# A change to a kernel

A Trainium2 kernel in raw Bass. Each change is traced through the code before it is run; then its result is given, and at the end why.

## The inputs

From the reference program:

~~~python
kernel_name = 'mk_adj_ffn_d1_adj_r2_d910b6'
~~~

The reference program's inputs, by name, type and shape:

~~~text
x: float32 [64, 128, 128]
adj: float32 [64, 128, 128]
L0_gnn_Wv: float32 [128, 128]
L0_gnn_bv: float32 [128]
L0_gnn_Wk: float32 [128, 128]
L0_gnn_bk: float32 [128]
L0_gnn_Wq: float32 [128, 128]
L0_gnn_bq: float32 [128]
L0_gnn_Wo: float32 [128, 128]
L0_gnn_bo: float32 [128]
L0_ffn_Wr: float32 [128, 8]
L0_ffn_br: float32 [8]
L0_ffn_W1: float32 [8, 128, 256]
L0_ffn_b1: float32 [8, 256]
L0_ffn_W2: float32 [8, 256, 128]
L0_ffn_b2: float32 [8, 128]
L0_ffn_gamma: float32 [128]
L0_ffn_beta: float32 [128]
~~~

## The kernel

This version passes the check below. Parts that the changes do not touch are left out, as marked.

~~~python
from contextlib import ExitStack
import concourse.bass as bass
from concourse import mybir
F32 = mybir.dt.float32
I32 = mybir.dt.int32
U32 = mybir.dt.uint32
ALU = mybir.AluOpType
ACT = mybir.ActivationFunctionType
AX = mybir.AxisListType
P = 128
G = 4
TOP = 2
NEG = 9000000000000000.0
LN_EPS = 1e-5
RSQRT_MAGIC = float(0x5F3759DF)
NEWTONS = 3
CHAIN1 = 4
CHAIN2 = 4 + 3 * NEWTONS
STORE_LAG = 5
WARM = (9, 6, 5, 2, 1, 1)
CAPACITY_FACTOR = 1.25
def wait(engine, semaphore, value):
    if not isinstance(value, int) or value > 0:
        engine.wait_ge(semaphore, value)
def is_last(i, n):
    return isinstance(i, int) and i == n - 1
def after(engine, semaphore, i, value=1):
    if not isinstance(i, int):
        engine.wait_ge(semaphore, value)
def run_steps(engine, body, first, loop_from, loop_to, end):
    for s in range(first, loop_from):
        body(0, s)
    with engine.Fori(loop_from // 2, loop_to // 2) as i:
        body(i, 0)
        body(i, 1)
    for s in range(loop_to, end):
        body(0, s)
def build(nc, x, adj, Wv, bv, Wk, bk, Wq, bq, Wo, bo, Wr, br, W1, b1, W2, b2, gamma, beta, out):
    GRAPHS, NODES, D = x.shape
    E, _, FF = W1.shape
    FC = FF // P
    GROUPS = GRAPHS // G
    GD = G * D
    W1C = FF + FC
    CAPACITY = float(-(-GRAPHS * NODES * CAPACITY_FACTOR // E))
    assert NODES == P and D == P and FF % P == 0 and GRAPHS % (2 * G) == 0
    def live(g):
        return not isinstance(g, int) or 0 <= g < GROUPS
    def chained(s):
        return live(s + 2) or live(s - 3)
    def ln_columns(s):
        return 0 if live(s + 2) else G, 2 * G if live(s - 3) else G
    GUESSES = sum(chained(s) for s in range(-3, GROUPS + 5))
    bias2_dram = nc.dram_tensor("bias2_scratch", (GRAPHS, D), F32).ap()
    ctx = ExitStack()
    with ctx:
        def sb(name, shape, dt=F32):
            return ctx.enter_context(nc.sbuf_tensor(name, shape, dt))
        def bank(name):
            return ctx.enter_context(nc.psum_tensor(name, [P, GD], F32))
        def sem(name):
            return ctx.enter_context(nc.semaphore(name))
        x_res = sb("x_res", [P, GRAPHS * D])
        xl_res = sb("xl_res", [P, GRAPHS * D])
# ... lines 65 to 69 left out
        wq_sb, wk_sb, wv_sb, wo_sb = (sb(n, [P, D]) for n in ("wq_sb", "wk_sb", "wv_sb", "wo_sb"))
# ... lines 71 to 76 left out
        NROWS = 3 + E * FC
# ... lines 78 to 85 left out
        kT = sb("kT", [P, GD])
# ... lines 87 to 92 left out
        rel = sb("rel", [P, GD])
        xl = sb("xl", [P, 2, GD])
        neg_max = sb("neg_max", [P, 2, G])
        den = sb("den", [P, 2, G])
# ... lines 97 to 122 left out
        neg_mr = sb("neg_mr", [P, 2, G])
        b_p, b_t, b_s, b_y, b_q, b_k, b_v, b_w = (bank("bank_" + n) for n in "ptsyqkvw")
        h_banks, y_banks = (b_q, b_k, b_p, b_y), (b_v, b_w, b_s, b_t)
        x_in = [sem(f"x_in{n}") for n in range(2)]
        adj_in = [sem(f"adj_in{n}") for n in range(2)]
# ... lines 128 to 135 left out
        xn_ready, xnT_in_psum, xnT_ready = sem("xn_ready"), sem("xnT_in_psum"), sem("xnT_ready")
        q_in_psum, k_in_psum, v_in_psum = sem("q_in_psum"), sem("k_in_psum"), sem("v_in_psum")
        q_ready, k_ready, v_ready = sem("q_ready"), sem("k_ready"), sem("v_ready")
        vw_in_psum, vw_ready = sem("vw_in_psum"), sem("vw_ready")
        scores_in_psum, scores_masked = sem("scores_in_psum"), sem("scores_masked")
# ... lines 141 to 144 left out
        rden_ready, y_in_psum, rel_ready, x1_ready = (
            sem("rden_ready"), sem("y_in_psum"), sem("rel_ready"), sem("x1_ready"))
        xl_ready, xlT_in_psum, xlT_ready, mean_done = (
            sem("xl_ready"), sem("xlT_in_psum"), sem("xlT_ready"), sem("mean_done"))
        last_score_ready, last_xl_ready = sem("last_score_ready"), sem("last_xl_ready")
        mean_in_psum = sem("mean_in_psum")
        xl_saved = [sem(f"xl_saved{n}") for n in range(2)]
        route_pe, route_dve, route_act = sem("route_pe"), sem("route_dve"), sem("route_act")
        experts_ready = sem("experts_ready")
# ... lines 154 to 165 left out
        last_unit, last_scaled, last_final_ready = (
            sem("last_unit"), sem("last_scaled"), sem("last_final_ready"))
        def group(tensor, g):
            return tensor[:, bass.ds(g * GD, GD)]
        def graph(tensor, b):
            return tensor[:, bass.ds(b * D, D)]
        def places(engine, table, first, graphs, stride):
            at = table[0:1, bass.ds(first * TOP, graphs * TOP)]
            _, values = nc.values_load_multi_w_load_instructions(
                at, engines=[engine], min_val=0, max_val=(E - 1) * stride,
                skip_runtime_bounds_check_because="top-2 of E experts")
            return values
        def by_graph(ap):
            return ap.rearrange("p (g n) -> p g n", g=G)
        def repeat(ap, times):
            return ap.unsqueeze(1).broadcast_to([ap.shape[0], times, ap.shape[1]])
        block = ctx.enter_context(nc.Block())
        @block.sync
        def _(sp):
            x_v = x.rearrange("b n d -> n b d")
            adj_v = adj.rearrange("b n m -> n b m")
            def load_x(i):
                for n in range(2):
                    wait(sp, x_in[n], 16 * i)
                    after(sp, x_in[n], i, 16)
                    sp.dma_start(by_graph(group(x_res, 2 * i + n)),
                                 x_v[:, bass.ds((2 * i + n) * G, G), :]).then_inc(x_in[n], 16)
            def load_adj(i):
                for n in range(2):
                    g = 2 * i + n
                    wait(sp, adj_in[n], 16 * i)
                    wait(sp, neg_mask_ready, g - 1)
                    wait(sp, scores_masked, g - 1)
                    after(sp, adj_in[n], i, 16)
                    sp.dma_start(by_graph(adj_sb[:, n, :]),
                                 adj_v[:, bass.ds(g * G, G), :]).then_inc(adj_in[n], 16)
            load_x(0)
            load_adj(0)
            load_x(1)
            sp.dma_start(wo_sb[:, :], Wo).then_inc(wo_in, 16)
            sp.dma_start(bo_bc[:, :], bo.unsqueeze(0).broadcast_to([P, D])).then_inc(wo_in, 16)
            load_x(2)
            load_adj(1)
            sp.dma_start(wr_sb[:, :], Wr).then_inc(late_w_in, 16)
            sp.dma_start(br_bc[:, :], br.unsqueeze(0).broadcast_to([GRAPHS, E])).then_inc(late_w_in, 16)
            sp.dma_start(b2_sb[:, :], b2).then_inc(late_w_in, 16)
            for dst, src in ((gamma_bc, gamma), (beta_bc, beta)):
                sp.dma_start(dst[:, :], src.unsqueeze(0).broadcast_to([P, D])).then_inc(late_w_in, 16)
            with sp.Fori(2, GROUPS // 2 - 1) as i:
                load_x(i + 1)
                load_adj(i)
            load_adj(GROUPS // 2 - 1)
            sp.dma_start(w1v[:, :, 0:FF], W1.rearrange("e d f -> d e f")).then_inc(w1_in, 16)
            sp.dma_start(w2_sb[:, :].rearrange("p (e c d) -> p e c d", e=E, c=FC),
                         W2.rearrange("e (c p) d -> p e c d", p=P)).then_inc(w2_in, 16)
            sp.wait_ge(experts_ready, 1)
            sp.wait_ge(w1_in, 16)
            sp.wait_ge(cols_ready, 2)
            def pick(g, j):
                at = places(mybir.EngineType.SP, w1_at, g * G + j, 1, W1C)
                wait(sp, gelu_done, (g - 1) * G + j + 1)
                after(sp, gelu_done, g)
                for k in range(TOP):
                    sp.dma_start(w1_pick[:, j, k, :], w1_sb[:, bass.ds(at[k], W1C)]
                                 ).then_inc(w1_moved[j // (G - 1)], 16)
            bias2_v = bias2_dram.rearrange("(g b) d -> g (b d)", b=G)
            def load_bias2(g, n):
                sp.dma_start(group(b2bc, g), bias2_v[bass.ds(g, 1), :]
                             .broadcast_to([P, GD])).then_inc(bias2_in[n], 16)
            out_v = out.rearrange("b n d -> n b d")
            def store(g):
                sp.wait_ge(final_ready, g + 1)
                after(sp, final_ready, g)
                sp.dma_start(out_v[:, bass.ds(g * G, G), :],
                             by_graph(group(x_res, g))).then_inc(out_done, 16)
            def group_step(i, c):
                g = 2 * i + c
                if live(g):
                    pick(g, 0)
                if live(g + 1):
                    wait(sp, bias2_in[(c + 1) % 2], 16 * (i + c // 2))
                    after(sp, bias2_in[(c + 1) % 2], i, 16)
                    load_bias2(g + 1, (c + 1) % 2)
                if live(g - STORE_LAG):
                    store(g - STORE_LAG)
                if live(g):
                    pick(g, G - 1)
# ... lines 253 to 256 left out
            load_bias2(1, 1)
            run_steps(sp, group_step, 1, 6, GROUPS - 2, GROUPS - 1 + STORE_LAG)
            for n in (1, 0):
                lo = GRAPHS - G + n * G // 2
# ... lines 261 to 266 left out
        def _(pool):
            nc.gpsimd.memset(ident[:, :], 0.0).then_inc(zeroed, 1)
            nc.gpsimd.memset(ones[:, :], 1.0).then_inc(const_ready, 1)
            nc.gpsimd.iota(iota_e[:, :], pattern=[[1, E]], base=0, channel_multiplier=0,
                           allow_small_or_imprecise_dtypes=True).then_inc(const_ready, 1)
            pool.wait_ge(zeroed, 1)
            nc.gpsimd.affine_select(out=ident[:, :], in_=ident[:, :], compare_op=ALU.not_equal,
                                    fill=1.0, base=0, pattern=[[-1, P]],
                                    channel_multiplier=1).then_inc(ident_ready, 1)
            for dst, src in ((wq_sb, Wq), (wk_sb, Wk), (wv_sb, Wv)):
                pool.dma_start(dst[:, :], src).then_inc(qkv_w_in, 16)
            def normalise(dst, g, par, ln, ready):
                def each(ap):
                    return ap[:, par, ln * G:(ln + 1) * G].unsqueeze(2).broadcast_to([P, G, D])
                nc.gpsimd.tensor_tensor(by_graph(dst), by_graph(group(x_res, g)), each(neg_mean),
                                        ALU.add).then_inc(centred[ln], 1)
                wait(pool, centred[ln], g + 1)
                nc.gpsimd.tensor_tensor(by_graph(dst), by_graph(dst), each(rstd),
                                        ALU.mult).then_inc(ready, 1)
            def step(i, c):
                s = 2 * i + c
                g = s + 1
                if live(g):
                    wait(pool, ln_ready, g + 1)
                    wait(pool, xnT_in_psum, g - 1)
                    normalise(xn[:, (c + 1) % 2, :], g, (c + 1) % 2, 0, xn_ready)
                g = s - 1
                if live(g) and not is_last(g, GROUPS):
                    wait(pool, scores_masked, g + 1)
                    wait(pool, neg_mask_ready, g + 1)
                    nc.gpsimd.tensor_tensor(score[:, :], score[:, :], neg_mask[:, :],
                                            ALU.add).then_inc(score_ready, 1)
                if live(s):
                    pool.wait_ge(adj_in[c % 2], 16 * (i + c // 2 + 1))
                    wait(pool, score_ready, s)
                g = s - 3
                if live(g) and not is_last(g, GROUPS):
                    wait(pool, ln_ready, g + 6)
                    wait(pool, xlT_in_psum, g - 1)
                    wait(pool, xl_saved[(c + 1) % 2], 16 * (i + (c - 3) // 2))
                    normalise(xl[:, (c + 1) % 2, :], g, c % 2, 1, xl_ready)
                g = s
                if live(g):
                    nc.gpsimd.tensor_scalar(neg_mask[:, :], adj_sb[:, c % 2, :], -1.0, NEG,
                                            ALU.add, ALU.mult).then_inc(neg_mask_ready, 1)
            run_steps(pool, step, -1, 6, 14, GROUPS + 3)
            def scale(g):
                nc.gpsimd.tensor_tensor(by_graph(group(xl_res, g)), by_graph(group(xl_res, g)),
                                        repeat(gamma_bc[:, :], G), ALU.mult).then_inc(scaled, 1)
            def shift(g):
                nc.gpsimd.tensor_tensor(by_graph(group(x_res, g)), by_graph(group(x_res, g)),
                                        repeat(beta_bc[:, :], G), ALU.add).then_inc(shifted, 1)
            def add(g):
                nc.gpsimd.tensor_tensor(group(x_res, g), group(x_res, g), group(xl_res, g),
                                        ALU.add).then_inc(final_ready, 1)
            def group_step(i, c):
                g = 2 * i + c
                if live(g) and not (isinstance(g, int) and g == 0):
                    wait(pool, bias2_in[c % 2], 16 * (i + (c + 1) // 2))
                    after(pool, bias2_in[c % 2], i, 16)
                    nc.gpsimd.tensor_tensor(group(xl_res, g), group(xl_res, g), group(b2bc, g),
                                            ALU.add).then_inc(res_ready, 1)
                if live(g):
                    shift(g)
                if live(g - 3):
                    wait(pool, unit_ready, g - 2)
                    after(pool, unit_ready, g)
                    scale(g - 3)
                    wait(pool, scaled, g - 2)
                    wait(pool, shifted, g - 2)
                    add(g - 3)
            pool.wait_ge(late_w_in, 16 * 5)
            for n in range(2):
                pool.wait_ge(xl_saved[n], 16 * (GROUPS // 2))
            run_steps(pool, group_step, 0, 4, GROUPS - 2, GROUPS + 2)
        @block.scalar
        def _(act):
            nc.scalar.preload_act_table_set("natural_log_exp_and_others")
            for n, src in enumerate((bq, bk, bv)):
                act.dma_start(bias_rows[n:n + 1, :], src.unsqueeze(0)).then_inc(rows_in, 16)
            act.dma_start(bias_rows[3:NROWS, :],
                          b1.rearrange("e (c p) -> (e c) p", p=P)).then_inc(rows_in, 16)
            def relu_of(dst, src, n, ready):
                nc.scalar.activation(dst[:, :], src[:, :], ACT.Relu,
                                     bias=bias_cols[:, n:n + 1]).then_inc(ready, 1)
            def save_xl(g, par):
                act.wait_ge(xlT_in_psum, g + 1)
                nc.scalar.activation(group(xlT_res, g), b_t[:, :],
                                     ACT.Copy).then_inc(xlT_ready, 1)
                if is_last(g, GROUPS):
                    act.wait_ge(last_xl_ready, 1)
                else:
                    act.wait_ge(xl_ready, g + 1)
                act.dma_start(group(xl_res, g), xl[:, par, :]).then_inc(xl_saved[par], 16)
            def step(i, c):
                s = 2 * i + c
                g = s
                if live(g):
                    act.wait_ge(xnT_in_psum, g + 1)
                    wait(act, v_in_psum, g)
                    nc.scalar.activation(xnT[:, :], b_t[:, :], ACT.Copy).then_inc(xnT_ready, 1)
                g = s - 2
                if live(g):
                    act.wait_ge(probT_in_psum, g + 1)
                    wait(act, y_in_psum, g)
                    nc.scalar.activation(probT[:, :], b_p[:, :], ACT.Copy).then_inc(probT_ready, 1)
                if chained(s):
                    lo, hi = ln_columns(s)
                    act.wait_ge(ln_chain, CHAIN1 * (s + 2) + 2)
                    wait(act, ln_ready, s + 2)
                    nc.scalar.activation(log_var[:, lo:hi], var_eps[:, lo:hi],
                                         ACT.Ln).then_inc(log_ready, 1)
                    act.wait_ge(log_ready, s + 3)
                    nc.scalar.activation(rough[:, lo:hi], log_var[:, lo:hi], ACT.Exp,
                                         scale=-0.5).then_inc(guess_ready, 1)
                if live(s - 4):
                    save_xl(s - 4, c % 2)
                g = s
                if live(g):
                    act.wait_ge(q_in_psum, g + 1)
                    if isinstance(g, int) and g == 0:
                        act.wait_ge(cols_ready, 1)
                    wait(act, scores_in_psum, g)
                    relu_of(qT, b_q, 0, q_ready)
                g = s - 2
                if live(g):
                    act.wait_ge(y_in_psum, g + 1)
                    act.wait_ge(rden_ready, g + 1)
                    wait(act, x1_ready, g)
                    for j in range(G):
                        last = nc.scalar.activation(rel[:, j * D:(j + 1) * D],
                                                    b_y[:, j * D:(j + 1) * D], ACT.Relu,
                                                    scale=rden[:, c % 2, j:j + 1])
                    last.then_inc(rel_ready, 1)
                g = s
                if live(g):
                    act.wait_ge(k_in_psum, g + 1)
                    relu_of(kT, b_k, 1, k_ready)
                    act.wait_ge(v_in_psum, g + 1)
                    wait(act, vw_in_psum, g)
                    relu_of(vT, b_v, 2, v_ready)
                g = s - 1
                if live(g):
                    act.wait_ge(max_ready, g + 1)
                    wait(act, probT_in_psum, g)
                    wait(act, rden_ready, g - 1)
                    for j in range(G):
                        last = nc.scalar.activation(
                            prob[:, j * P:(j + 1) * P], score[:, j * P:(j + 1) * P], ACT.Exp,
                            bias=neg_max[:, (c + 1) % 2, j:j + 1],
                            accum_out=den[:, (c + 1) % 2, j:j + 1])
                    last.then_inc(prob_ready, 1)
            run_steps(act, step, -2, 6, 12, GROUPS + 3)
            act.wait_ge(route_dve, 2)
            nc.scalar.activation(rt[:, 1, :], rt[:, 0, :], ACT.Exp, bias=r1[:, 0:1],
                                 accum_out=r1[:, 1:2]).then_inc(route_act, 1)
            save_xl(GROUPS - 1, (GROUPS - 1) % 2)
            act.wait_ge(route_dve, 8)
            nc.scalar.activation(rt[:, 5, :], rt[:, 4, :], ACT.Exp, bias=r1[:, 3:4],
                                 accum_out=r1[:, 4:5]).then_inc(route_act, 1)
            act.wait_ge(route_dve, 12)
            nc.scalar.activation(r1[:, 7:8], r1[:, 6:7], ACT.Exp,
                                 scale=r1[:, 5:6]).then_inc(route_act, 1)
            nc.scalar.preload_act_table(ACT.Gelu)
            def gelu(g, j):
                b = g * G + j
                act.wait_ge(h_in_psum, b + 1)
                wait(act, e_in_psum, b - G + 1)
                for k in range(TOP):
                    for f in range(FC):
                        at = (k * FC + f) * P
                        last = nc.scalar.activation(
                            hT[:, j, at:at + P], h_banks[j][:, at:at + P], ACT.Gelu,
                            bias=w1_pick[:, j, k, FF + f:FF + f + 1])
                last.then_inc(gelu_done, 1)
            def unit(g, j, at=0, end=G - 1):
                if j == 0:
                    wait(act, ln2_ready, g + 1)
                last = nc.scalar.activation(graph(xl_res, g * G + j), graph(xl_res, g * G + j),
                                            ACT.Identity, scale=rstd[:, at, j:j + 1],
                                            bias=neg_mr[:, at, j:j + 1])
                if j == end:
                    last.then_inc(unit_ready, 1)
            def group_step(g, gelus, units):
                for j in range(G):
                    if gelus:
                        gelu(g, j)
                    if units and j >= 2:
                        unit(g - 2, 2 * j - 4)
                        unit(g - 2, 2 * j - 3)
            group_step(0, True, False)
            group_step(1, True, False)
            with act.Fori(2, GROUPS) as g:
                group_step(g, True, True)
            group_step(GROUPS, False, True)
            nc.scalar.preload_act_table_set("natural_log_exp_and_others")
            act.wait_ge(ln2_chain, CHAIN2 * (GROUPS - 1) + 2)
            nc.scalar.activation(log_var[:, 0:G], var_eps[:, 0:G], ACT.Ln).then_inc(log_ready, 1)
            act.wait_ge(log_ready, GUESSES + 1)
            nc.scalar.activation(rough[:, 0:G], log_var[:, 0:G], ACT.Exp,
                                 scale=-0.5).then_inc(guess_ready, 1)
            for j in range(G // 2):
                unit(GROUPS - 1, j, 1, G // 2 - 1)
        @block.vector
        def _(dve):
            def rsqrt_op(n, chain, base, lo, hi, dst, ready):
                v, t, y = var_eps[:, lo:hi], newton_t[:, lo:hi], newton_y[:, lo:hi]
                dve.wait_ge(chain, base + n + 1)
                if n == 0:
                    op = nc.vector.tensor_scalar(halved[:, lo:hi], v.bitcast(I32), 1, None,
                                                 ALU.logical_shift_right)
                elif n == 1:
                    op = nc.vector.tensor_scalar(guess[:, lo:hi], halved[:, lo:hi], -1.0,
                                                 RSQRT_MAGIC, ALU.mult, ALU.add)
                else:
                    r, m = divmod(n - 2, 3)
                    prev = guess[:, lo:hi].bitcast(F32) if r == 0 else y
                    if m == 0:
                        op = nc.vector.tensor_tensor(t, prev, prev, ALU.mult)
                    elif m == 1:
                        op = nc.vector.scalar_tensor_tensor(t, t, -0.5, v, ALU.mult, ALU.mult)
                    else:
                        to = dst if r == NEWTONS - 1 else y
                        op = nc.vector.scalar_tensor_tensor(to, t, 1.5, prev, ALU.add, ALU.mult)
                op.then_inc(ready if n == 1 + 3 * NEWTONS else chain, 1)
            RSQRT_OPS = 2 + 3 * NEWTONS
            def bias_columns():
                dve.wait_ge(cols_in_psum, 1)
                nc.vector.tensor_copy(bias_cols[:, :], b_t[:, 0:3]).then_inc(cols_ready, 1)
                nc.vector.tensor_copy(w1v[:, :, FF:W1C],
                                      b_t[:, 3:NROWS].rearrange("p (e c) -> p e c", e=E)
                                      ).then_inc(cols_ready, 1)
            def step(i, c):
                s = 2 * i + c
                par, odd = c % 2, (c + 1) % 2
                def x_stats(js):
                    g = s + 3
                    if live(g):
                        for j in js:
                            op = nc.vector.bn_stats(stats[:, odd, j, :], graph(x_res, g * G + j))
                            if j == G - 1:
                                op.then_inc(stats1_done, 1)
                lo, hi = ln_columns(s)
                def refine(n):
# ... lines 511 to 516 left out
                    elif n == 1:
                        dve.wait_ge(ln_chain, CHAIN1 * (s + 2) + 3)
                        nc.vector.scalar_tensor_tensor(t, t, -0.5, v, ALU.mult,
                                                       ALU.mult).then_inc(ln_chain, 1)
                    else:
                        dve.wait_ge(ln_chain, CHAIN1 * (s + 2) + 4)
                        nc.vector.scalar_tensor_tensor(rstd[:, par, lo:hi], t, 1.5, y, ALU.add,
                                                       ALU.mult).then_inc(ln_ready, 1)
                if live(s + 2):
# ... lines 526 to 529 left out
                if chained(s):
                    wait(dve, xl_ready, s - 4)
                if live(s + 3):
                    dve.wait_ge(x_in[odd], 16 * (i + (c + 3) // 2 + 1))
                g = s - 2
                if live(g):
                    wait(dve, rel_ready, g - 1)
                    dve.wait_ge(prob_ready, g + 1)
                    nc.vector.reciprocal(rden[:, par, :], den[:, par, :]).then_inc(rden_ready, 1)
                if chained(s):
                    for j in range(lo, hi):
                        op = nc.vector.bn_aggr(mv[:, par, j, :], stats[:, par, j, :])
                    op.then_inc(ln_chain, 1)
                x_stats((0,))
                if chained(s):
                    dve.wait_ge(ln_chain, CHAIN1 * (s + 2) + 1)
                    nc.vector.tensor_scalar(var_eps[:, lo:hi], mv[:, par, lo:hi, 1], LN_EPS, None,
                                            ALU.add).then_inc(ln_chain, 1)
                    nc.vector.tensor_scalar(neg_mean[:, par, lo:hi], mv[:, par, lo:hi, 0], -1.0,
                                            None, ALU.mult)
                if isinstance(s, int) and s == -1:
# ... lines 551 to 576 left out
                if is_last(s - 3, GROUPS):
                    g = s - 3
                    dve.wait_ge(ln_ready, s + 3)
                    dve.wait_ge(xlT_in_psum, g - 1)
                    dve.wait_ge(xl_saved[odd], 16 * (g // 2))
                    for j in range(G):
                        op = nc.vector.tensor_scalar(
                            xl[:, odd, j * D:(j + 1) * D], graph(x_res, g * G + j),
                            neg_mean[:, par, G + j:G + j + 1], rstd[:, par, G + j:G + j + 1],
                            ALU.add, ALU.mult)
                    op.then_inc(last_xl_ready, 1)
                    g = s - 1
                if live(g):
# ... lines 590 to 594 left out
                    nc.vector.tensor_reduce(neg_max[:, odd, :], by_graph(score[:, :]), AX.X,
                                            ALU.max, negate=True).then_inc(max_ready, 1)
                g = s - 2
                if live(g):
# ... lines 599 to 602 left out
                def mean_sums(g):
                    if is_last(g, GROUPS):
                        dve.wait_ge(mean_in_psum, 1)
                        nc.vector.tensor_copy(mean_sum[:, g * G:], b_w[:, 0:G]
                                              ).then_inc(mean_done, 1)
                    elif live(g):
                        dve.wait_ge(xlT_ready, g + 1)
                        nc.vector.tensor_reduce(mean_sum[:, bass.ds(g * G, G)],
                                                by_graph(group(xlT_res, g)),
                                                AX.X, ALU.add).then_inc(mean_done, 1)
# ... lines 613 to 623 left out
            count = [0]
            def then(op, needed=True):
                count[0] += 1
                op.then_inc(route_dve, 1)
                if needed:
                    dve.wait_ge(route_dve, count[0])
            def columns(n):
                return r1[:, n:n + 1]
# ... lines 632 to 654 left out
            def diagonal(lo):
                return vec.tensor_tensor(
                    picked_diag[:, lo:lo + TOP, :], repeat(ident[0:GRAPHS, 0:GRAPHS], TOP),
                    picked[:, lo:lo + TOP].unsqueeze(2).broadcast_to([GRAPHS, TOP, GRAPHS]),
                    ALU.mult)
# ... lines 660 to 681 left out
            def pick_places(first, graphs):
                return places(mybir.EngineType.DVE, w1_at, first, graphs, W1C)
            def pick(g, j, at):
                wait(dve, gelu_done, (g - 1) * G + j + 1)
                for k in range(TOP):
                    vec.tensor_copy(w1_pick[:, j, k, :],
                                    w1_sb[:, bass.ds(at[k], W1C)]
                                    ).then_inc(w1_picked, 1)
# ... lines 690 to 694 left out
            for n in range(2):
                dve.wait_ge(xl_saved[n], 16 * (GROUPS // 2))
            vec.tensor_tensor(group(xl_res, 0), group(xl_res, 0), b_s[:, :], ALU.add
                              ).then_inc(first_res_ready, 1)
            for j in range(1, G - 1):
                pick(0, j, at[TOP * j:])
            dve.wait_ge(experts_ready, 3)
            def z_of(g, j, k):
# ... lines 703 to 705 left out
                if k == 0:
                    dve.wait_ge(e_in_psum, b + 1)
                    if j == 0:
                        if isinstance(g, int) and g == 0:
                            dve.wait_ge(first_res_ready, 1)
                        else:
                            dve.wait_ge(res_ready, g)
                else:
                    dve.wait_ge(z0_done, b + 1)
                vec.scalar_tensor_tensor(graph(xl_res, b), by[:, at:at + D],
                                         w_bc[:, k, bass.ds(b, 1)], graph(xl_res, b),
                                         ALU.mult, ALU.add).then_inc((z0_done, z_done)[k], 1)
            def z_stats(b, j):
                vec.bn_stats(stats[:, 0, j, :], graph(xl_res, b)).then_inc(zstats_done, 1)
            def aggregate(g):
                for j in range(G):
                    op = vec.bn_aggr(mv[:, 0, j, :], stats[:, 0, j, :])
                op.then_inc(ln2_chain, 1)
            def chain_op(g, n):
# ... lines 725 to 729 left out
                elif n < RSQRT_OPS:
                    if n == RSQRT_OPS - 1:
                        wait(dve, unit_ready, g)
                    rsqrt_op(n, ln2_chain, base + 1, 0, G, rstd[:, 0, 0:G], ln2_chain)
                else:
                    dve.wait_ge(ln2_chain, base + RSQRT_OPS + 2)
                    vec.scalar_tensor_tensor(neg_mr[:, 0, :], mv[:, 0, 0:G, 0], -1.0, rstd[:, 0, 0:G],
                                             ALU.mult, ALU.mult).then_inc(ln2_ready, 1)
            def group_step(g, zs, chain, picks, ops=3):
                if picks:
                    at = pick_places((g + 1) * G + 1, G - 2)
                if chain:
                    dve.wait_ge(zstats_done, g * G)
                n = -1
                for j in range(G):
                    if picks and 0 < j < G - 1:
                        pick(g + 1, j, at[TOP * (j - 1):])
                    if zs:
                        z_of(g, j, 0)
                    if chain and j == 0:
                        aggregate(g - 1)
                    if zs and j > 0:
                        dve.wait_ge(z_done, g * G + j)
                    if chain and n <= RSQRT_OPS:
                        chain_op(g - 1, n)
                    if zs and j > 0:
                        z_stats(g * G + j - 1, j - 1)
                    if chain and n < RSQRT_OPS:
                        chain_op(g - 1, n + 1)
                    if zs:
                        z_of(g, j, 1)
                    if chain:
                        for m in range(n + 2, min(n + ops, RSQRT_OPS + 1)):
                            chain_op(g - 1, m)
                    n += ops
                if zs:
                    dve.wait_ge(z_done, g * G + G)
                if chain:
                    for n in range(n, RSQRT_OPS + 1):
                        chain_op(g - 1, n)
                if zs:
                    z_stats(g * G + G - 1, G - 1)
            group_step(0, True, False, True)
            with dve.Fori(1, GROUPS - 1) as g:
                group_step(g, True, True, True)
            g = GROUPS - 1
            group_step(g, True, True, False, 7)
            dve.wait_ge(zstats_done, GRAPHS)
            aggregate(g)
            dve.wait_ge(ln2_chain, CHAIN2 * g + 1)
            vec.tensor_scalar(var_eps[:, 0:G], mv[:, 0, 0:G, 1], LN_EPS, None,
                              ALU.add).then_inc(ln2_chain, 1)
            dve.wait_ge(guess_ready, GUESSES + 1)
            v, r, root = newton_t[:, 0:G], rough[:, 0:G], rstd[:, 1, 0:G]
            vec.tensor_tensor(v, r, r, ALU.mult).then_inc(ln2_chain, 1)
            dve.wait_ge(ln2_chain, CHAIN2 * g + 3)
            vec.scalar_tensor_tensor(v, v, -0.5, var_eps[:, 0:G], ALU.mult,
                                     ALU.mult).then_inc(ln2_chain, 1)
            dve.wait_ge(ln2_chain, CHAIN2 * g + 4)
            vec.scalar_tensor_tensor(root, v, 1.5, r, ALU.add, ALU.mult).then_inc(ln2_chain, 1)
            dve.wait_ge(ln2_chain, CHAIN2 * g + 5)
            vec.scalar_tensor_tensor(neg_mr[:, 1, :], mv[:, 0, 0:G, 0], -1.0, root,
                                     ALU.mult, ALU.mult).then_inc(ln2_ready, 1)
            dve.wait_ge(ln2_ready, GROUPS)
            for j in range(G // 2, G):
                op = vec.tensor_scalar(graph(xl_res, g * G + j), graph(xl_res, g * G + j),
                                       root[:, j:j + 1], neg_mr[:, 1, j:j + 1], ALU.mult, ALU.add)
            op.then_inc(last_unit, 1)
            for n in (1, 0):
                cut = slice((g * G + n * G // 2) * D, (g * G + (n + 1) * G // 2) * D)
                u = xl_res[:, cut].rearrange("p (g n) -> p g n", g=G // 2)
                if n == 0:
                    dve.wait_ge(unit_ready, GROUPS)
                else:
                    dve.wait_ge(last_unit, 1)
                vec.tensor_tensor(u, u, repeat(gamma_bc[:, :], G // 2), ALU.mult
                                  ).then_inc(last_scaled, 1)
                dve.wait_ge(last_scaled, 2 - n)
                dve.wait_ge(shifted, GROUPS)
                vec.tensor_tensor(x_res[:, cut], x_res[:, cut], xl_res[:, cut], ALU.add
                                  ).then_inc(last_final_ready, 1)
        @block.tensor
        def _(pe):
            def keep_busy(dst, times):
                for _ in range(times):
                    nc.tensor.matmul(dst[:, 0:2 * P], ones[:, 0:P], ones[:, 0:2 * P], start=True,
                                     stop=True)
            pe.wait_ge(const_ready, 1)
            keep_busy(b_p, WARM[0])
# ... lines 819 to 824 left out
            def transposes(dst, src, done):
                for j in range(G):
                    op = nc.tensor.transpose(dst[:, j * P:(j + 1) * P], src[:, j * P:(j + 1) * P],
                                             ident[:, :])
                op.then_inc(done, 1)
            def products(dst, left, right, done):
                for j in range(G):
                    cut = slice(j * P, (j + 1) * P)
                    op = nc.tensor.matmul(dst[:, cut], left[:, cut],
                                          right[:, cut] if right.shape[-1] == GD else right,
                                          start=True, stop=True)
                op.then_inc(done, 1)
            def step(i, c):
                s = 2 * i + c
                g = s
                if live(g):
                    pe.wait_ge(xn_ready, g + 1)
                    wait(pe, xlT_ready, g - 4)
                    transposes(b_t, xn[:, c % 2, :], xnT_in_psum)
                g = s - 1
                if live(g):
                    pe.wait_ge(q_ready, g + 1)
                    pe.wait_ge(k_ready, g + 1)
                    wait(pe, scores_masked, g)
                    products(b_s, qT, kT, scores_in_psum)
                    if isinstance(g, int) and g == 0:
                        pe.wait_ge(wo_in, 16 * 2)
                    pe.wait_ge(v_ready, g + 1)
                    wait(pe, vw_ready, g)
                    products(b_w, vT, wo_sb[:, :], vw_in_psum)
                g = s - 2
                if live(g):
                    pe.wait_ge(prob_ready, g + 1)
                    wait(pe, probT_ready, g)
                    transposes(b_p, prob, probT_in_psum)
                g = s - 4
                if live(g) and not is_last(g, GROUPS):
                    pe.wait_ge(xl_ready, g + 1)
                    if live(s):
                        wait(pe, xnT_ready, s + 1)
                    else:
                        wait(pe, xlT_ready, g)
                    transposes(b_t, xl[:, c % 2, :], xlT_in_psum)
                def project(w, dst, done, free):
                    if live(s):
                        pe.wait_ge(xnT_ready, s + 1)
                        wait(pe, free, s)
                        nc.tensor.matmul(dst[:, :], w[:, :], xnT[:, :], start=True,
                                         stop=True).then_inc(done, 1)
                project(wq_sb, b_q, q_in_psum, q_ready)
                g = s - 2
                if live(g):
                    pe.wait_ge(probT_ready, g + 1)
                    pe.wait_ge(vw_ready, g + 1)
                    wait(pe, rel_ready, g)
                    products(b_y, probT, vw[:, c % 2, :], y_in_psum)
                project(wk_sb, b_k, k_in_psum, k_ready)
                project(wv_sb, b_v, v_in_psum, v_ready)
            run_steps(pe, step, 0, 6, 16, GROUPS + 3)
            keep_busy(b_p, WARM[1])
            last_xl = xl[:, (GROUPS - 1) % 2, :]
            pe.wait_ge(last_xl_ready, 1)
            for j in range(G):
                op = nc.tensor.matmul(b_w[:, j:j + 1], last_xl[:, j * D:(j + 1) * D],
                                      ones[:, 0:1], start=True, stop=True)
            op.then_inc(mean_in_psum, 1)
            pe.wait_ge(mean_done, GROUPS)
            pe.wait_ge(late_w_in, 16 * 5)
            pe.wait_ge(const_ready, 2)
            nc.tensor.matmul(b_s[0:GRAPHS, 0:E], mean_sum[:, :], wr_sb[:, :], start=True,
                             stop=True).then_inc(route_pe, 1)
            pe.wait_ge(xlT_ready, GROUPS - 1)
            transposes(b_t, last_xl, xlT_in_psum)
            pe.wait_ge(route_dve, 4)
            nc.tensor.matmul(b_s[0:GRAPHS, E:2 * E], ones[0:GRAPHS, 0:GRAPHS], rt[:, 2, :],
                             start=True, stop=True).then_inc(route_pe, 1)
            keep_busy(b_p, WARM[2])
            def spread(dst, lo, step):
                pe.wait_ge(route_dve, step)
                nc.tensor.matmul(dst[:, 0:TOP * GRAPHS], ones[0:GRAPHS, 0:P],
                                 picked_diag[:, lo:lo + TOP, :].rearrange("b q c -> b (q c)"),
                                 start=True, stop=True).then_inc(route_pe, 1)
            spread(b_w, TOP, 14)
            keep_busy(b_p, WARM[3])
# ... lines 909 to 913 left out
            pe.wait_ge(route_dve, 22)
            nc.tensor.matmul(b_y[0:GRAPHS, 0:D], denseT[:, :], b2_sb[:, :], start=True,
                             stop=True).then_inc(route_pe, 1)
            for j in range(G):
                op = nc.tensor.matmul(b_s[:, j * D:(j + 1) * D],
                                      denseT[:, j:j + 1].broadcast_to([E, P]), b2_sb[:, :],
                                      start=True, stop=True)
            op.then_inc(first_res_in_psum, 1)
            pe.wait_ge(w2_in, 16)
            pe.wait_ge(experts_ready, 2)
            pe.wait_ge(xlT_ready, GROUPS)
            def hidden(g, j):
# ... lines 926 to 928 left out
                elif j == 0:
                    pe.wait_ge(w1_moved[0], 16 * TOP * g)
                else:
                    pe.wait_ge(w1_moved[1], 16 * TOP * (g + 1))
                wait(pe, gelu_done, b - G + 1)
                for k in range(TOP):
                    for f in range(FC):
                        at = (k * FC + f) * P
                        op = nc.tensor.matmul(h_banks[j][:, at:at + P],
                                              w1_pick[:, j, k, f * P:(f + 1) * P],
                                              graph(xlT_res, b), start=True, stop=True)
                op.then_inc(h_in_psum, 1)
            def experts(b, j, at):
                pe.wait_ge(gelu_done, b + 1)
                wait(pe, z_done, b - G + 1)
                for k in range(TOP):
                    for f in range(FC):
                        op = nc.tensor.matmul(y_banks[j][:, k * D:(k + 1) * D],
                                              hT[:, j, (k * FC + f) * P:(k * FC + f + 1) * P],
                                              w2_sb[:, bass.ds(at[k] + f * D, D)],
                                              start=(f == 0), stop=(f == FC - 1))
                op.then_inc(e_in_psum, 1)
            LAG = 2
            def group_step(g, lagging):
                first = 0 if lagging else LAG
                at = places(mybir.EngineType.PE, w2_at, g * G + first - LAG, G - first, FC * D)
                for j in range(G):
                    if not lagging and j == G - 1:
                        pe.wait_ge(experts_ready, 3)
                        pe.wait_ge(bias2_ready, 1)
                    hidden(g, j)
                    if j >= first:
                        n = TOP * (j - first)
                        if isinstance(g, int) and g == 1 and j == 0:
                            pe.wait_ge(first_res_ready, 1)
                        experts(g * G + j - LAG, (j - LAG) % G, at[n:n + TOP])
            group_step(0, False)
            group_step(1, True)
            with pe.Fori(2, GROUPS) as g:
                group_step(g, True)
            at = places(mybir.EngineType.PE, w2_at, GRAPHS - LAG, LAG, FC * D)
            for n in range(LAG):
                experts(GRAPHS - LAG + n, G - LAG + n, at[n * TOP:(n + 1) * TOP])
_INS = ["x", "adj", "L0_gnn_Wv", "L0_gnn_bv", "L0_gnn_Wk", "L0_gnn_bk", "L0_gnn_Wq", "L0_gnn_bq",
        "L0_gnn_Wo", "L0_gnn_bo", "L0_ffn_Wr", "L0_ffn_br", "L0_ffn_W1", "L0_ffn_b1", "L0_ffn_W2",
        "L0_ffn_b2", "L0_ffn_gamma", "L0_ffn_beta"]
def kernel(**inputs):
    import numpy as np
    import concourse.bacc as bacc
    from concourse.bass_utils import run_bass_kernel_spmd
    nc = bacc.Bacc("TRN2", target_bir_lowering=False, num_devices=1)
    arrays, args = {}, []
    for name in _INS:
        a = np.ascontiguousarray(inputs[name])
        arrays["in_" + name] = a
        args.append(nc.dram_tensor("in_" + name, a.shape, mybir.dt.from_np(a.dtype),
                                   kind="ExternalInput").ap())
    result = nc.dram_tensor("out_0", inputs["x"].shape, F32, kind="ExternalOutput").ap()
# ... lines 987 to 990 left out
~~~

## The check

Each version is built for the chip and then run in the instruction-level simulator with its race detector on. The run must end, and the outputs must be finite and agree with the reference within bounds. A version can fail by a data race, a semaphore race, a deadlock, NaN or inf, wrong values, a read of memory that it has not written, or a refusal by the build. The simulator fills memory that was never written with NaN and refuses most reads of bytes that still belong to an earlier tile.

## Change 1, to the kernel above

~~~diff
--- before.py
+++ after.py
@@ -190,9 +190,15 @@
                     after(sp, x_in[n], i, 16)
                     sp.dma_start(by_graph(group(x_res, 2 * i + n)),
                                  x_v[:, bass.ds((2 * i + n) * G, G), :]).then_inc(x_in[n], 16)
-            def load_adj(i):
+            def save_xl(g, n):
+                wait(sp, xl_ready, g + 1)
+                after(sp, xl_ready, g)
+                sp.dma_start(group(xl_res, g), xl[:, n, :]).then_inc(xl_saved[n], 16)
+            def load_adj(i, saving=False):
                 for n in range(2):
                     g = 2 * i + n
+                    if saving:
+                        save_xl(g - 4, n)
                     wait(sp, adj_in[n], 16 * i)
                     wait(sp, neg_mask_ready, g - 1)
                     wait(sp, scores_masked, g - 1)
@@ -213,11 +219,16 @@
                 sp.dma_start(dst[:, :], src.unsqueeze(0).broadcast_to([P, D])).then_inc(late_w_in, 16)
             with sp.Fori(2, GROUPS // 2 - 1) as i:
                 load_x(i + 1)
-                load_adj(i)
-            load_adj(GROUPS // 2 - 1)
+                load_adj(i, True)
+            load_adj(GROUPS // 2 - 1, True)
             sp.dma_start(w1v[:, :, 0:FF], W1.rearrange("e d f -> d e f")).then_inc(w1_in, 16)
             sp.dma_start(w2_sb[:, :].rearrange("p (e c d) -> p e c d", e=E, c=FC),
                          W2.rearrange("e (c p) d -> p e c d", p=P)).then_inc(w2_in, 16)
+            for n in range(2):
+                save_xl(GROUPS - 4 + n, n)
+            for n, ready, count in ((0, xl_ready, GROUPS - 1), (1, last_xl_ready, 1)):
+                sp.wait_ge(ready, count)
+                sp.dma_start(group(xl_res, GROUPS - 2 + n), xl[:, n, :]).then_inc(xl_saved[n], 16)
             sp.wait_ge(experts_ready, 1)
             sp.wait_ge(w1_in, 16)
             sp.wait_ge(cols_ready, 2)
@@ -349,15 +360,10 @@
             def relu_of(dst, src, n, ready):
                 nc.scalar.activation(dst[:, :], src[:, :], ACT.Relu,
                                      bias=bias_cols[:, n:n + 1]).then_inc(ready, 1)
-            def save_xl(g, par):
+            def keep_xlT(g):
                 act.wait_ge(xlT_in_psum, g + 1)
                 nc.scalar.activation(group(xlT_res, g), b_t[:, :],
                                      ACT.Copy).then_inc(xlT_ready, 1)
-                if is_last(g, GROUPS):
-                    act.wait_ge(last_xl_ready, 1)
-                else:
-                    act.wait_ge(xl_ready, g + 1)
-                act.dma_start(group(xl_res, g), xl[:, par, :]).then_inc(xl_saved[par], 16)
             def step(i, c):
                 s = 2 * i + c
                 g = s
@@ -380,7 +386,7 @@
                     nc.scalar.activation(rough[:, lo:hi], log_var[:, lo:hi], ACT.Exp,
                                          scale=-0.5).then_inc(guess_ready, 1)
                 if live(s - 4):
-                    save_xl(s - 4, c % 2)
+                    keep_xlT(s - 4)
                 g = s
                 if live(g):
                     act.wait_ge(q_in_psum, g + 1)
@@ -388,6 +394,8 @@
                         act.wait_ge(cols_ready, 1)
                     wait(act, scores_in_psum, g)
                     relu_of(qT, b_q, 0, q_ready)
+                    act.wait_ge(k_in_psum, g + 1)
+                    relu_of(kT, b_k, 1, k_ready)
                 g = s - 2
                 if live(g):
                     act.wait_ge(y_in_psum, g + 1)
@@ -400,8 +408,6 @@
                     last.then_inc(rel_ready, 1)
                 g = s
                 if live(g):
-                    act.wait_ge(k_in_psum, g + 1)
-                    relu_of(kT, b_k, 1, k_ready)
                     act.wait_ge(v_in_psum, g + 1)
                     wait(act, vw_in_psum, g)
                     relu_of(vT, b_v, 2, v_ready)
@@ -420,7 +426,7 @@
             act.wait_ge(route_dve, 2)
             nc.scalar.activation(rt[:, 1, :], rt[:, 0, :], ACT.Exp, bias=r1[:, 0:1],
                                  accum_out=r1[:, 1:2]).then_inc(route_act, 1)
-            save_xl(GROUPS - 1, (GROUPS - 1) % 2)
+            keep_xlT(GROUPS - 1)
             act.wait_ge(route_dve, 8)
             nc.scalar.activation(rt[:, 5, :], rt[:, 4, :], ACT.Exp, bias=r1[:, 3:4],
                                  accum_out=r1[:, 4:5]).then_inc(route_act, 1)
@@ -458,8 +464,8 @@
             group_step(1, True, False)
             with act.Fori(2, GROUPS) as g:
                 group_step(g, True, True)
+            nc.scalar.preload_act_table_set("natural_log_exp_and_others")
             group_step(GROUPS, False, True)
-            nc.scalar.preload_act_table_set("natural_log_exp_and_others")
             act.wait_ge(ln2_chain, CHAIN2 * (GROUPS - 1) + 2)
             nc.scalar.activation(log_var[:, 0:G], var_eps[:, 0:G], ACT.Ln).then_inc(log_ready, 1)
             act.wait_ge(log_ready, GUESSES + 1)
@@ -770,10 +776,10 @@
                 if zs:
                     z_stats(g * G + G - 1, G - 1)
             group_step(0, True, False, True)
-            with dve.Fori(1, GROUPS - 1) as g:
-                group_step(g, True, True, True)
+            run_steps(dve, lambda i, c: group_step(2 * i + c, True, True, True), 1, 2, GROUPS - 2,
+                      GROUPS - 1)
             g = GROUPS - 1
-            group_step(g, True, True, False, 7)
+            group_step(g, True, True, False, 5)
             dve.wait_ge(zstats_done, GRAPHS)
             aggregate(g)
             dve.wait_ge(ln2_chain, CHAIN2 * g + 1)
@@ -872,13 +878,13 @@
                         nc.tensor.matmul(dst[:, :], w[:, :], xnT[:, :], start=True,
                                          stop=True).then_inc(done, 1)
                 project(wq_sb, b_q, q_in_psum, q_ready)
+                project(wk_sb, b_k, k_in_psum, k_ready)
                 g = s - 2
                 if live(g):
                     pe.wait_ge(probT_ready, g + 1)
                     pe.wait_ge(vw_ready, g + 1)
                     wait(pe, rel_ready, g)
                     products(b_y, probT, vw[:, c % 2, :], y_in_psum)
-                project(wk_sb, b_k, k_in_psum, k_ready)
                 project(wv_sb, b_v, v_in_psum, v_ready)
             run_steps(pe, step, 0, 6, 16, GROUPS + 3)
             keep_busy(b_p, WARM[1])
~~~

### Trace

1. The hunks, in order.
   - SP gains `save_xl(g, n)`: waits `xl_ready`, DMA from `xl[:, n, :]` to `group(xl_res, g)`, +16 on `xl_saved[n]`. `load_adj` gains `saving` and calls it with `g - 4`.
   - The SP loop and `load_adj(GROUPS // 2 - 1, True)` save. After the W1/W2 loads come four more saves.
   - ACT's `save_xl` becomes `keep_xlT`: no DMA, no `xl_ready`/`last_xl_ready` wait.
   - ACT: the call is renamed; `relu_of(kT, b_k, ...)` moves ahead of the `rel` activations.
   - ACT: the natural-log preload moves before `group_step(GROUPS, False, True)`.
   - DVE: `Fori(1, GROUPS - 1)` becomes `run_steps(..., 1, 2, GROUPS - 2, GROUPS - 1)`; the last group's `ops` goes from 7 to 5.
   - PE: `project(wk_sb, b_k, ...)` moves ahead of the y products.

2. Sizes. PE runs its dynamic loop over s = 6..15 with `live(s)` true for a register, and Pool's reaches s = 13 without meeting the last group at s+1 = 14. This fits GROUPS = 16 and GRAPHS = 64, used below.

3. Is each group saved once, from the right slot? Loop i = 2: g = 4, 5 saves 0, 1 from slots 0, 1. i = 4 saves 4, 5. i = 6 saves 8, 9. `load_adj(7, True)` saves 10, 11. The next loop saves 12, 13, and the last 14 (slot 0, `xl_ready` ≥ 15) and 15 (slot 1, `last_xl_ready` ≥ 1). Pool writes `xl[:, (c + 1) % 2, :]` for g = s-3, which is slot g % 2; DVE writes group 15 to `odd`, at s = 18 slot 1. Pool skips the last group, so `xl_ready` tops out at exactly 15. Each `xl_saved[n]` ends at 16·8, which both DVE and Pool await before using `xl_res`. Complete.

4. Can a slot be overwritten while SP still reads it? Pool waits `wait(pool, xl_saved[(c + 1) % 2], 16 * (i + (c - 3) // 2))`. At s = 5 (i=0, c=5), g = 2 waits 16, save 0. At s = 10 (i=5, c=0), g = 7 waits 16·3: saves 1, 3, 5. At s = 17, g = 14 waits 16·7: saves 0..12. DVE's group 15 waits `16 * (g // 2)` = 112, saves 1..13. The write-after-read is closed. Two DMAs in flight on one semaphore would blur partial counts, a hazard the Trainium skill's DMA page describes. Save g+2 waits `xl_ready` ≥ g+3, which follows Pool's wait for save g to finish, so same-semaphore saves never overlap. Group 15 gets the same through `last_xl_ready`.

5. Does SP now block itself into a cycle? Save k sits ahead of the adjacency load of k+4.
   - Save k needs Pool's xl part at step k+3, which comes after `adj_in` for s = k+3. SP issues adj k+3 before save k. At k = 0, adj 3 came from `load_adj(1)`.
   - `load_x(i + 1)` follows save 2i-5. That save needs Pool step 2i-2, hence `ln_ready` ≥ g+6 = 2i+1, produced by DVE step 2i-2. That DVE step awaits x group 2i+1, from `load_x(i)`, already issued. DVE step 2i-1 is the first that needs `load_x(i + 1)`.
   - Pool step 2i-2 also needs `scores_masked` ≥ 2i-2, from scores of group 2i-3 at the same DVE and PE step; xn for group 2i-2 was made in Pool step 2i-3. Parts of that DVE step are unseen, but its printed waits name nothing later.
   - Pool's need for save g-2 (step 5 after k: s = k+5) comes after adj k+3's conditions, `scores_masked` ≥ k+2, produced at DVE step k+2.
   At the tail, save 12 needs Pool step 15, fed by adj 15, issued already. No cycle appears.

6. The waits removed from ACT: `xl_ready` g+1 and `last_xl_ready`. ACT now touches only `b_t` and `xlT_res` there, behind `xlT_in_psum` ≥ g+1, and PE had itself waited `xl_ready` (or `last_xl_ready`) before those transposes. ACT's later `unit` works in place on `xl_res`, gated by `ln2_ready`; DVE raises that only after awaiting both `xl_saved` totals. Ordering survives the DMA's change of queue.

7. The k reorder. PE order is now q(s), k(s), y(s-2), v(s); ACT order q relu, k relu, rel(s-2), v relu. Both agree. At s = 2: k project waits `k_ready` ≥ 2, from ACT step 1; it needs neither `probT_ready` nor `vw_ready`, which still stand before y. Is kT overwritten under the scores matmuls? `wait(act, scores_in_psum, g)` stands before the q relu and thus before the k relu. `xnT` remains protected by ACT's `wait(act, v_in_psum, g)`, since v is last of the three. `b_k` is its own bank and its rewrite waits `k_ready`, so no two engines meet in it. `cols_ready` at g = 0 still precedes both relus. Harmless.

8. The table move. `group_step(GROUPS, False, True)` runs only units for group 14, all `ACT.Identity`. The Trainium skill's ScalarE page says cheap functions, identity among them, sit in every set as filler, so the natural-log set serves. All gelu calls come before it.

9. DVE loop coverage: `body(0, 1)` gives g = 1; Fori 1..6 gives 2..13; the tail gives g = 14. This equals the old range 1..14. For int g = 1, `chain_op(0, ...)` gets g = 0, where `wait(dve, unit_ready, 0)` is dropped, equivalent to waiting for zero. `pick(2, j, ...)` waits `gelu_done` ≥ 4+j+1 as before. `places` is emitted more often, with four values each; group 0 already used int arguments. Lines 725 to 729 and 703 to 705 are unseen, and nothing is rested on them.

10. Does `ops=5` run every chain op once? RSQRT_OPS = 11. j=0, n=-1: -1, 0, then m in 1..3. j=1, n=4: 4, 5, then 6..8. j=2, n=9: 9, 10, then 11. j=3, n=14: none; the trailing range from 19 is empty. Ops -1..11 appear once in order, so `ln2_chain` still gains 13 per group with the aggregate. Op 10 waits `unit_ready` ≥ 14, ACT's units of group 13 after `gelu(15, 3)`. That needs hidden 63 and experts 59; PE's earlier experts 60 wait `z_done` ≥ 57, group 14. Nothing there needs DVE's group 15, and the wait now comes later than it did. No hang.

11. Weighing. No fault was followed to a failure. The riskiest new access is SP's read of `xl` and write of `xl_res` inside the adjacency loop; Pool's `wait(pool, xl_saved[(c + 1) % 2], ...)` closes the overwrite, and adj k+3 being issued before save k closes the deadlock. Remaining doubt lies in the unseen lines of DVE's step and chain. The forecast is a pass.

Verdict before the run: it passes the check (chance of passing: 90 in 100).

### Result

The version passed the check.

## Why change 1 passed

A near version deadlocked:

~~~text
DeadlockException: Deadlock detected!
simulate(): machine quiescent with 5 timeline(s) still parked — deadlock:
  Core 0: SP waits for PL, PL waits for SP.
  The program has branches, so an instruction said to be still to come may never run.
  Core 0: SP is stuck at I-140 (EventSemaphore, just before kernel.py:207): xl_ready (Sem146) is 1 and must be >= 2. PL I-731 (TensorTensor, kernel.py:296) would add 1, but comes 2 instructions after I-728, where PL is stuck; 7 more instructions would add to it.
[cut]
~~~

From that version to this one:

~~~diff
--- before.py
+++ after.py
@@ -191,7 +191,13 @@
                     sp.dma_start(by_graph(group(x_res, 2 * i + n)),
                                  x_v[:, bass.ds((2 * i + n) * G, G), :]).then_inc(x_in[n], 16)
-            def load_adj(i):
+            def save_xl(g, n):
+                wait(sp, xl_ready, g + 1)
+                after(sp, xl_ready, g)
+                sp.dma_start(group(xl_res, g), xl[:, n, :]).then_inc(xl_saved[n], 16)
+            def load_adj(i, saving=False):
                 for n in range(2):
                     g = 2 * i + n
+                    if saving:
+                        save_xl(g - 4, n)
                     wait(sp, adj_in[n], 16 * i)
                     wait(sp, neg_mask_ready, g - 1)
@@ -200,10 +206,4 @@
                     sp.dma_start(by_graph(adj_sb[:, n, :]),
                                  adj_v[:, bass.ds(g * G, G), :]).then_inc(adj_in[n], 16)
-            def save_xl(i):
-                for n in range(2):
-                    g = 2 * i + n
-                    wait(sp, xl_ready, g + 1)
-                    after(sp, xl_ready, i)
-                    sp.dma_start(group(xl_res, g), xl[:, n, :]).then_inc(xl_saved[n], 16)
             load_x(0)
             load_adj(0)
@@ -220,12 +220,11 @@
             with sp.Fori(2, GROUPS // 2 - 1) as i:
                 load_x(i + 1)
-                save_xl(i - 2)
-                load_adj(i)
-            save_xl(GROUPS // 2 - 3)
-            load_adj(GROUPS // 2 - 1)
+                load_adj(i, True)
+            load_adj(GROUPS // 2 - 1, True)
             sp.dma_start(w1v[:, :, 0:FF], W1.rearrange("e d f -> d e f")).then_inc(w1_in, 16)
             sp.dma_start(w2_sb[:, :].rearrange("p (e c d) -> p e c d", e=E, c=FC),
                          W2.rearrange("e (c p) d -> p e c d", p=P)).then_inc(w2_in, 16)
-            save_xl(GROUPS // 2 - 2)
+            for n in range(2):
+                save_xl(GROUPS - 4 + n, n)
             for n, ready, count in ((0, xl_ready, GROUPS - 1), (1, last_xl_ready, 1)):
                 sp.wait_ge(ready, count)
~~~

The risk was the place of the saves in SP's queue. `save_xl(k)` needs Pool's second `normalise` at step k+3. In that step `pool.wait_ge(adj_in[c % 2], 16 * (i + c // 2 + 1))` comes before it and needs the adjacency of group k+3.

In the near version `save_xl(i - 2)` issued saves 0 and 1 before `load_adj(2)` sent groups 4 and 5. Save 1 waits `xl_ready` ≥ 2, raised in Pool step 4, and that step first waits `adj_in[0]` ≥ 48, group 4's load. The message shows SP at `xl_ready` 1, needing 2, and PL stuck two instructions before the raising `TensorTensor`. The printed part does not name what I-728 waits for, but it says that PL waits for SP. Of the waits in Pool's step 4 up to that `TensorTensor`, only `adj_in` is on a semaphore that SP raises, since the `xl_saved` wait has the value 0 there and is dropped.

Here `save_xl(g - 4, n)` stands before each single load, so the order is save 0, adj 4, save 1, adj 5. When save k waits, adj k+3 has already been issued, for k = 1 by the load just above it. The deciding rule is in the code: SP issues in program order, so a wait must not precede the load that feeds its own producer.

On a chip. No chip run of this version is shown, and a pass in the simulator leaves that open.

The trace in hindsight. Step 5 decided the case: "SP issues adj k+3 before save k" is the property that the near version lacked at k = 1, where adj 4 came after save 1. Its counts recompute: save 2i-5 needs Pool step 2i-2 and `ln_ready` ≥ 2i+1, which DVE reaches with x group 2i+1 from `load_x(i)`. The coverage in step 3, the slot waits in step 4 and ops -1 to 11 in step 10 also recompute. Steps 5, 9 and 10 touch left-out DVE lines; the pass settles in the simulator the doubt about them that step 11 kept.

To carry over. When a DMA with a wait moves onto a queue that also issues loads, check for each trip that every load its producer waits for is issued earlier on that queue, element by element and not by pairs.
